# A change to a kernel

A Trainium2 kernel in raw Bass. Each change is traced through the code before it is run; then its result is given, and at the end why.

## The inputs

From the reference program:

~~~python
kernel_name = 'mk_adj_resnorm_d1_adj_r2_1f7e69'
_drawn_inputs = setup_inputs
def setup_inputs(seed: int=0):
    np.random.seed(seed)
    _w = jnp.asarray
    def _rec_inputs():
        import jax
        import jax.numpy as jnp
        _gk = jax.random.key(seed)
        x = -0.0001071 + 1.001 * jax.random.normal(jax.random.fold_in(_gk, 1), (8, 1500, 64), jnp.float32)
        _w = (1.0 + jnp.arange(1500, dtype=jnp.float32)) ** (-0.5)
        _w = _w / _w.mean()
        _pij = jnp.clip(0.0106667 * _w[:, None] * _w[None, :], 0.0, 1.0)
        _a = jax.random.uniform(jax.random.fold_in(_gk, 2), (8, 1500, 1500)) < _pij
        _af = _a.astype(jnp.float32)
        adj = _af
        return (x, adj)
    x, adj = _rec_inputs()
    def _L0_gnn_setup():
        import jax, jax.numpy as jnp
        import numpy as np
        B, N, F = (2, 1500, 64)
        H, OUT, ATT = (4, 16, 16)
        DENSITY = 0.01
        key = jax.random.key(seed)
        ks = jax.random.split(key, 6)
        h = jax.random.normal(ks[0], (B, N, F), dtype=jnp.float32)
        a = (jax.random.uniform(ks[1], (B, N, N)) < DENSITY).astype(jnp.float32)
        glorot = lambda k, shape: jax.random.uniform(k, shape, jnp.float32, -1.0, 1.0) * jnp.sqrt(6.0 / (shape[-2] + shape[-1]))
        kernel = glorot(ks[2], (H, F, OUT))
        attention_kernel = glorot(ks[3], (H, F, ATT))
        attention_kernel_2 = glorot(ks[4], (H, F, ATT))
        bias = jax.random.normal(ks[5], (1, 1, H, OUT), dtype=jnp.float32) * 0.01
        return {'h': h, 'a': a, 'kernel': kernel, 'attention_kernel': attention_kernel, 'attention_kernel_2': attention_kernel_2, 'bias': bias}
    _L0_gnn_all = _L0_gnn_setup()
    _L0_gnn_in = {k: v for k, v in _L0_gnn_all.items() if k in ('kernel', 'attention_kernel', 'attention_kernel_2', 'bias')}
    del _L0_gnn_all
    return {'x': x, 'adj': adj, 'L0_gnn_kernel': _L0_gnn_in['kernel'], 'L0_gnn_attention_kernel': _L0_gnn_in['attention_kernel'], 'L0_gnn_attention_kernel_2': _L0_gnn_in['attention_kernel_2'], 'L0_gnn_bias': _L0_gnn_in['bias']}
def setup_inputs(seed=0):
    import zlib
    import numpy as np
    out = dict(_drawn_inputs(seed))
    spreads = {}
    factors = {'L0_gnn_bias': 7.56}
    for name, (base, spread) in spreads.items():
        noise = np.random.default_rng([zlib.crc32(name.encode()), seed]).standard_normal(out[name].shape)
        drawn = base * np.exp(spread * noise) if base else spread * noise
        out[name] = jnp.asarray(drawn.astype(out[name].dtype))
    for name, factor in factors.items():
        out[name] = (out[name] * factor).astype(out[name].dtype)
    return out
~~~

## The kernel

This version passes the check below. Parts that the changes do not touch are left out, as marked.

~~~python
from contextlib import ExitStack
import concourse.bass as bass
from concourse import mybir
F32 = mybir.dt.float32
BF16 = mybir.dt.bfloat16
I32 = mybir.dt.int32
ALU = mybir.AluOpType
ACT = mybir.ActivationFunctionType
AX_X = mybir.AxisListType.X
P = 128
B, N, F, H, D = 8, 1500, 64, 4, 16
T = 125
NT = N // T
SJ = 4
W = SJ * T
NS = NT // SJ
NPAD = 1536
# ... lines 18 to 29 stand in the diff
KR = D * len(SELF_PART)
SAFE = 60.0
# ... lines 32 to 55 stand in the diff
            return ctx.enter_context(nc.sbuf_tensor(name, shape, dt))
        def sem(name):
            return ctx.enter_context(nc.semaphore(name))
# ... lines 59 to 62 left out
        head_sum = sb("head_sum", [P, 2 * H], F32)
        x_sb = [sb(f"x_sb{p}", [P, NT, F], F32) for p in range(2)]
        xT = sb("xT", [F, N], F32)
# ... lines 66 to 78 stand in the diff
        rden = sb("rden", [P, SJ * H], F32)
        ob = sb("ob", [P, SJ, HF], F32)
        yb = sb("yb", [P, SJ, HF], F32)
# ... lines 82 to 88 left out
        norm_t = sb("norm_t", [P, P], F32)
        flag_f = sb("flag_f", [P, 4], F32)
        safe = [sb(f"safe{p}", [1, 1], I32) for p in range(2)]
# ... lines 92 to 105 stand in the diff
        splits = sem("splits")
        stacks_in = sem("stacks_in")
        scored = sem("scored")
# ... lines 109 to 115 stand in the diff
        resid = sem("resid")
        squared = sem("squared")
        epi = sem("epi")
        mean_ready = sem("mean_ready")
        centered = sem("centered")
# ... lines 121 to 129 stand in the diff
        big_scored = sem("big_scored")
        big_read = sem("big_read")
        big_max = sem("big_max")
# ... lines 133 to 144 stand in the diff
            batch(0, 0, first=True)
            with eng.Fori(0, B // 2 - 1) as i:
                batch(2 * i + 1, 1)
                batch(2 * i + 2, 0)
            batch(B - 1, 1, last=True)
        @block.sync
        def _(sp):
# ... lines 152 to 168 stand in the diff
            sp.dma_start(w_proj[:, 0:HF].rearrange("f (h d) -> f h d", h=H),
                         w_self.rearrange("h f d -> f h d")).then_inc(weights_in, 16)
            sp.dma_start(w_proj[:, HF:2 * HF].rearrange("f (h d) -> f h d", h=H),
                         w_other.rearrange("h f d -> f h d")).then_inc(weights_in, 16)
            sp.dma_start(w_val[:, :].rearrange("f (h d) -> f h d", h=H),
# ... lines 174 to 193 stand in the diff
                             cent[par][0:T, :, :]).then_inc(stored[par], 16)
            def batch(b, par, first=False, last=False):
                sp.wait_ge(safe_ready, at(b, 1, 1))
# ... lines 197 to 284 stand in the diff
                pool.wait_ge(mean_ready, at(b, NS, st + 1))
                if st == 0:
                    pool.wait_ge(stored[par], (b - par) * 8 + 16)
                pool.tensor_tensor(rows, yb[0:T, :, :], mean[0:T, :].unsqueeze(2).broadcast_to([T, SJ, HF]),
                                   ALU.subtract).then_inc(centered, 1)
                pool.wait_ge(centered, at(b, NS, st + 1))
                pool.tensor_tensor(sq[0:T, :, :], rows, rows, ALU.mult).then_inc(squared, 1)
            def scale_rows(b, par):
# ... lines 293 to 327 stand in the diff
                    j = 6 * r + 2 * k
                    m = nc.tensor.transpose(misc[:, k * T:(k + 1) * T],
# ... lines 330 to 332 left out
            def proj_round(r, n):
                pe.wait_ge(misc_free, n)
                nc.tensor.matmul(misc[:, 0:W], w_proj[:, :], xT[:, r * W:(r + 1) * W],
                                 start=True, stop=True).then_inc(misc_full, 1)
            def vals_round(r, n):
                pe.wait_ge(misc_free, n)
                for c in range(8 * r, min(8 * r + 8, NT)):
                    m = nc.tensor.matmul(misc[0:T, (c - 8 * r) * HF:(c - 8 * r + 1) * HF], xT[:, c * T:(c + 1) * T],
                                         w_val[:, :], start=True, stop=True)
                m.then_inc(misc_full, 1)
# ... lines 343 to 351 stand in the diff
                m.then_inc(misc_full, 1)
            def prep_round(buf, r, n, split_done):
# ... lines 354 to 361 left out
            def out_round(n):
                pe.wait_ge(misc_free, n)
# ... lines 364 to 395 stand in the diff
                pe.wait_ge(expd, at(b, UB, BANKS))
                pe.sem_inc(gate, 1)
                with pe.Fori(0, NT) as t:
                    for h in range(H):
                        pe.wait_ge(big_read, at(b, MAXIMA, h) + t * H)
                        for k in range(NS):
                            m = nc.tensor.matmul(z[0:T, 3 * (h % 2) + k, 0:W],
                                                 self_st[par][0:KR, h, bass.ts(t, T)],
                                                 other_st[par][0:KR, h, k * W:(k + 1) * W], start=True, stop=True,
                                                 skip_group_check=True)
                        m.then_inc(big_scored, 1)
# ... lines 407 to 443 stand in the diff
                            pe.wait_ge(x_in, at(b, 16, 32))
                        prep_round(1 - par, n, use(b, PREP_PLACE[n]), at(b, SPLITS, 2 * SPLITS))
                    if u % UNITS == OUT_AT and not (first and u == OUT_AT):
# ... lines 447 to 455 stand in the diff
        def _(act):
            act.sem_inc(expd, BANKS)
# ... lines 458 to 474 stand in the diff
            dve.sem_inc(resid, 1)
# ... lines 476 to 482 stand in the diff
                    for k in range(2):
                        m = nc.vector.tensor_copy(
                            xT[:, 6 * T * r:6 * T * (r + 1)].rearrange("f (j k n) -> f j k n", k=2, n=T)[:, :, k, :],
                            misc[k * F:(k + 1) * F, 0:3 * T].rearrange("f (j n) -> f j n", n=T))
                    m.then_inc(misc_free, 1)
                elif r < PROJ_ROUNDS:
                    s0 = (r - XT_ROUNDS) * W
                    nc.vector.tensor_copy(proj[:, s0:s0 + W], misc[:, 0:W]).then_inc(misc_free, 1)
                elif r < VALS_ROUNDS:
                    c0 = 8 * (r - PROJ_ROUNDS)
                    c1 = min(c0 + 8, NT)
                    nc.vector.tensor_copy(vals[buf][0:T, c0:c1, :, 0:D],
                                          misc[0:T, 0:(c1 - c0) * HF].rearrange("p (c h d) -> p c h d", c=c1 - c0, h=H)
                                          ).then_inc(misc_free, 1)
                elif r == VALS_ROUNDS:
                    nc.vector.reduce_max(norm[0:T, 0:2 * H],
                                         misc[0:T, 0:NT * 2 * H].rearrange("p (c k) -> p k c", k=2 * H),
                                         axis=AX_X).then_inc(misc_free, 1)
# ... lines 501 to 514 left out
            def large_scores(b):
# ... lines 516 to 530 left out
                dve.wait_ge(big_max, at(b, MAXIMA + NT, MAXIMA + NT))
                nc.vector.tensor_scalar(tmp, mx, -BIG / 1024, None, ALU.is_gt).then_inc(big_parts, 1)
                dve.wait_ge(big_parts, at(b, PARTS, 1))
                nc.vector.scalar_tensor_tensor(tmp, mx, -1.0, tmp, ALU.mult, ALU.mult).then_inc(big_parts, 1)
                dve.wait_ge(big_parts, at(b, PARTS, 2))
                nc.vector.scalar_tensor_tensor(mx, tmp, 1.0 + GAIN, tmp, ALU.mult, ALU.min).then_inc(big_parts, 1)
                dve.wait_ge(big_turned, at(b, 1, 1))
                turned, left = z[0:MAXIMA, 0, 0:T], row_tmp[0:MAXIMA, 0:T]
                nc.vector.tensor_copy(max_part[0][:, :], turned).then_inc(big_parts, 1)
                dve.wait_ge(big_parts, at(b, PARTS, 4))
                nc.vector.tensor_tensor(left, turned, max_part[0][:, :], ALU.subtract).then_inc(big_parts, 1)
                dve.wait_ge(big_parts, at(b, PARTS, 5))
                nc.vector.tensor_copy(max_part[1][:, :], left).then_inc(big_parts, 1)
                dve.wait_ge(big_parts, at(b, PARTS, 6))
# ... lines 545 to 561 stand in the diff
                    nc.vector.tensor_scalar(den[0:T, :], summed[:, :, D], 1e-30, None, ALU.max).then_inc(epi, 1)
                elif step == 2:
                    dve.wait_ge(epi, at(b, 4 * NS, 4 * st + 1))
                    nc.vector.reciprocal(rden[0:T, :], den[0:T, :]).then_inc(epi, 1)
                elif step == 3:
                    dve.wait_ge(epi, at(b, 4 * NS, 4 * st + 2))
                    nc.vector.tensor_tensor(ob[0:T, :, :].rearrange("p j (h d) -> p (j h) d", d=D),
                                            summed[:, :, 0:D],
                                            rden[0:T, :].unsqueeze(2).broadcast_to([T, SJ * H, D]),
                                            ALU.mult).then_inc(misc_free, 1)
                elif step == 4:
                    dve.wait_ge(misc_free, misc_n + 1)
                    nc.vector.tensor_tensor(ob[0:T, :, :], ob[0:T, :, :],
                                            bias_rep[0:T, :].unsqueeze(1).broadcast_to([T, SJ, HF]),
                                            ALU.add).then_inc(epi, 1)
                elif step == 5:
                    dve.wait_ge(epi, at(b, 4 * NS, 4 * st + 3))
# ... lines 579 to 592 left out
            def inverse_root(step, b):
                v, y, t = var[0:T, :], rstd[0:T, :], nwt[0:T, :]
                dve.wait_ge(newton, at(b, NEWTON, NS + step))
                if step == 0:
                    nc.vector.tensor_scalar(v, v, 1.0 / HF, EPS, ALU.mult, ALU.add).then_inc(newton, 1)
# ... lines 598 to 600 left out
                elif step == 2:
                    dve.wait_ge(normed, at(b, 1, 1))
                    nc.vector.tensor_scalar(y.bitcast(I32), t.bitcast(I32), -1.0, float(0x5F3759DF),
                                            ALU.mult, ALU.add).then_inc(newton, 1)
                elif step % 3 == 0:
                    nc.vector.tensor_tensor(t, y, y, ALU.mult).then_inc(newton, 1)
                elif step % 3 == 1:
                    nc.vector.scalar_tensor_tensor(t, t, -0.5, v, ALU.mult, ALU.mult).then_inc(newton, 1)
# ... lines 609 to 617 stand in the diff
                dve.sem_inc(gate, 1)
                small = dve.value_load(safe[par][0:1, 0:1], min_val=0, max_val=1)
                with dve.If(small == 0):
                    large_scores(b)
                with dve.Else():
# ... lines 623 to 632 stand in the diff
                        finish(FINISH_AT.index(u % UNITS), k - 1, b, par,
                               use(b, (OUT_PLACE_LAST if last else OUT_PLACE)[k]))
# ... lines 635 to 640 stand in the diff
                inverse_root(step, B - 1)
_INS = ["x", "adj", "L0_gnn_kernel", "L0_gnn_attention_kernel", "L0_gnn_attention_kernel_2", "L0_gnn_bias"]
# ... lines 643 to 657 left out
~~~

## The check

Each version is built for the chip and then run in the instruction-level simulator with its race detector on. The run must end, and the outputs must be finite and agree with the reference within bounds. A version can fail by a data race, a semaphore race, a deadlock, NaN or inf, wrong values, a read of memory that it has not written, or a refusal by the build. The simulator fills memory that was never written with NaN and refuses most reads of bytes that still belong to an earlier tile. The race detector takes semaphore waits and drains, with what follows from them, as order. Queue order serves between TensorE's matmuls and transposes, except in the row-tile case below; on another engine it does not order a compute instruction's write after an earlier compute instruction's read, whatever the distance. It also counts as data races, when nothing orders them, two engines on one PSUM bank and 32-partition quadrant, reads included; two matmuls from different row tiles of one tiling mode into one bank and quadrant; and two Pool instructions in which different Q7 cores both read or both write the same 16 partitions, the cores being counted from each operand's start partition. A wait on an engine's compute instruction covers its earlier compute instructions. Most reads of SBUF or PSUM bytes last written under another tensor's name are refused, padding included.

## Change 1, to the kernel above

~~~diff
--- before.py
+++ after.py
@@ -18,12 +18,19 @@
 UNITS = H * NT
 UB = NS * UNITS
 BANKS = 6
-LEAD = 4
+PROBS = 4
+LOWS = 4
+VALUES_LAG = 12
+KINDS = "adedaede"
+LIFT_LAG = 3
+RELU_LEAD = 3
+COMBINE_LAG = 3
 HF = H * D
 OW = 32
 BIG = 2.0 ** 100
 GAIN = 4.0
-SCALE = 0.05
+LOW = 0.05
+HIGH = 0.25
 EPS = 1e-5
 SELF_PART = (0, 0, 1, 1, 0, 2)
 OTHER_PART = (0, 1, 0, 1, 2, 0)
@@ -32,24 +39,31 @@
 ROOT_STEPS = 3
 ROOT = 3 + 3 * ROOT_STEPS
 NEWTON = NS + ROOT - 1
-SPLITS = 6
+SPLITS = 6 * NS
 MAXIMA = NT * H
 PARTS = 7
-CONSTS = 13
-STACK_DMAS = 2 * H * len(SELF_PART)
+CONSTS = 10
+STACK_DMAS = 2 * len(SELF_PART)
 XT_ROUNDS = 2
 PROJ_ROUNDS = XT_ROUNDS + NS
 VALS_ROUNDS = PROJ_ROUNDS + 2
 PREP_ROUNDS = VALS_ROUNDS + 3
 ROUNDS = PREP_ROUNDS + NS
-PREP_AT = [26, 30, 34, 38, 42, 64, 68, 78, 82, 88]
-OUT_AT = 6
-FINISH_AT = (3, 9, 13, 15, 17, 19, 21, 23, 29)
-ROOT_AT = 33
+PREP_AT = [32, 36, 40, 44, 48, 52, 56, 80, 84, 88]
+OUT_AT = 16
+FINISH_AT = (7, 15, 17, 19, 21, 23, 25, 27, 37)
+CENTER_AT = 30
+ROOT_AT = 39
+SCALE_AT = 64
 _USES = [n for _, n in sorted([(u, n) for n, u in enumerate(PREP_AT)] + [(UNITS * k + OUT_AT, -1 - k) for k in range(NS)])]
 PREP_PLACE = [1 + _USES.index(k) for k in range(PREP_ROUNDS)]
 OUT_PLACE = [1 + _USES.index(-1 - k) for k in range(NS)]
 OUT_PLACE_LAST = [1, 2, 3]
+def kind(u):
+    return KINDS[u % len(KINDS)]
+def nth(kinds, u):
+    return sum(kind(v) in kinds for v in range(u + 1))
+A_UNITS, D_UNITS, E_UNITS = (nth(k, UB - 1) for k in "ade")
 def gat_layer(nc, x, adj, w_feat, w_self, w_other, bias, out):
     with ExitStack() as ctx:
         def sb(name, shape, dt):
@@ -66,13 +80,13 @@
         proj = sb("proj", [P, N], F32)
         rest = sb("rest", [P, N], F32)
         parts = [sb(f"part{k}", [P, N], BF16) for k in range(3)]
-        self_st = [sb(f"self_st{p}", [KR, H, N], BF16) for p in range(2)]
+        self_st = [sb(f"self_st{p}", [KR + 3, H, N], BF16) for p in range(2)]
         other_st = [sb(f"other_st{p}", [KR, H, NPAD], BF16) for p in range(2)]
         vals = [sb(f"vals{p}", [P, NT, H, OW], F32) for p in range(2)]
-        stage = sb("stage", [P, SJ, N], F32)
-        am1 = [sb(f"am1_{k}", [P, SJ, NPAD], BF16) for k in range(2)]
-        shift = sb("shift", [P, H, NT, T], BF16)
-        probs = sb("probs", [P, 3, H, W], F32)
+        edges = [sb(f"edges{k}", [P, SJ, NPAD], F32) for k in range(2)]
+        edge_w = sb("edge_w", [P, T], BF16)
+        probs = sb("probs", [P, PROBS, H, W], F32)
+        low = sb("low", [P, LOWS, W], F32)
         relu_dve = sb("relu_dve", [P, 2, W], F32)
         o_sb = sb("o_sb", [P, W], F32)
         den = sb("den", [P, SJ * H], F32)
@@ -92,14 +106,14 @@
         row_max = sb("row_max", [P, P], F32)
         row_tmp = sb("row_tmp", [P, P], F32)
         max_part = [sb(f"max_part{k}", [MAXIMA, T], BF16) for k in range(3)]
-        zero_row = sb("zero_row", [P, T], BF16)
+        shift_w = sb("shift_w", [KR + 3, P], BF16)
+        parts_dram = nc.dram_tensor("parts_dram", (3, P, N), BF16).ap()
         z = ctx.enter_context(nc.psum_tensor("z", [P, 6, 512], F32))
         numer = ctx.enter_context(nc.psum_tensor("numer", [P, 512], F32))
         misc = ctx.enter_context(nc.psum_tensor("misc", [P, 512], F32))
         weights_in = sem("weights_in")
         x_in = sem("x_in")
-        stage_in = [sem(f"stage_in{j}") for j in range(SJ)]
-        stage_free = sem("stage_free")
+        edges_in = [sem(f"edges_in{k}") for k in range(2)]
         consts = sem("consts")
         misc_full = sem("misc_full")
         misc_free = sem("misc_free")
@@ -109,7 +123,10 @@
         half = sem("half")
         leaky_act = sem("leaky_act")
         leaky_dve = sem("leaky_dve")
-        masked = sem("masked")
+        relu_large = sem("relu_large")
+        lifted = sem("lifted")
+        lifted_large = sem("lifted_large")
+        combined = sem("combined")
         expd = sem("expd")
         pv_done = sem("pv_done")
         numer_free = sem("numer_free")
@@ -121,9 +138,11 @@
         newton = sem("newton")
         rstd_ready = sem("rstd_ready")
         normed = sem("normed")
-        shift_ready = sem("shift_ready")
         pads = sem("pads")
-        am1_init = sem("am1_init")
+        ident_ready = sem("ident_ready")
+        vals_init = sem("vals_init")
+        edges_init = sem("edges_init")
+        parts_out = sem("parts_out")
         flag = sem("flag")
         safe_ready = sem("safe_ready")
         big_adj_in = sem("big_adj_in")
@@ -133,12 +152,13 @@
         big_turned = sem("big_turned")
         big_parts = sem("big_parts")
         shift_in = sem("shift_in")
-        shift_zeroed = sem("shift_zeroed")
         gate = sem("gate")
         stored = [sem(f"stored{p}") for p in range(2)]
         block = ctx.enter_context(nc.Block())
         def at(b, per, n):
             return b * per + n
+        def edges_count(b, par, st):
+            return (b - par) * (16 * NS // 2) + 16 * ((par * NS + st) // 2 + 1)
         def use(b, n):
             return b * ROUNDS + (PREP_ROUNDS - 1 + n)
         def batches(eng, batch):
@@ -152,17 +172,23 @@
             def load_x(b, buf):
                 sp.dma_start(x_sb[buf][0:T, :, :],
                              x[b, :, :].rearrange("(j p) f -> p j f", p=T)).then_inc(x_in, 16)
-            def load_adj(b, tile, j):
-                sp.dma_start(stage[0:T, j, :], adj[b, tile * T:(tile + 1) * T, :]).then_inc(stage_in[j], 16)
-            def stack(buf):
+            def load_edges(b, par, st):
+                sp.dma_start(edges[(par * NS + st) % 2][0:T, :, 0:N],
+                             adj[b, st * W:(st + 1) * W, :].rearrange("(j p) n -> p j n", p=T)
+                             ).then_inc(edges_in[(par * NS + st) % 2], 16)
+            def stack(buf, k, done, written):
+                sp.wait_ge(splits, done + (NS, 3 * NS, 6 * NS)[k])
+                sp.dma_start(parts_dram[k, :, :], parts[k][:, :]).then_inc(parts_out, 16)
+                sp.wait_ge(parts_out, written + 16 * (k + 1))
                 for g in range(len(SELF_PART)):
                     rows = slice(g * D, (g + 1) * D)
-                    for h in range(H):
-                        sp.dma_start(self_st[buf][rows, h, :],
-                                     parts[SELF_PART[g]][h * D:(h + 1) * D, :]).then_inc(stacks_in, 16)
-                        sp.dma_start(other_st[buf][rows, h, 0:N],
-                                     parts[OTHER_PART[g]][HF + h * D:HF + (h + 1) * D, :]).then_inc(stacks_in, 16)
-            sp.sem_inc(shift_zeroed, 16)
+                    if SELF_PART[g] == k:
+                        sp.dma_start(self_st[buf][rows, :, :],
+                                     parts_dram[k, 0:HF, :].rearrange("(h d) n -> d h n", h=H)).then_inc(stacks_in, 16)
+                    if OTHER_PART[g] == k:
+                        sp.dma_start(other_st[buf][rows, :, 0:N],
+                                     parts_dram[k, HF:2 * HF, :].rearrange("(h d) n -> d h n", h=H)
+                                     ).then_inc(stacks_in, 16)
             sp.sem_inc(stored[0], 16)
             sp.sem_inc(stored[1], 16)
             load_x(0, 0)
@@ -174,20 +200,18 @@
                          w_feat.rearrange("h f d -> f h d")).then_inc(weights_in, 16)
             sp.dma_start(bias_rep[:, :],
                          bias.rearrange("a b h d -> (a b) (h d)").broadcast_to([P, HF])).then_inc(weights_in, 16)
-            for j in range(SJ):
-                load_adj(0, j, j)
-            sp.wait_ge(splits, SPLITS - 1)
-            sp.wait_ge(consts, CONSTS)
-            stack(0)
-            def shift_rows(k):
-                return shift[T + k:T + k + 1, :, :, :].rearrange("p h j n -> p (h j) n")
-            def large_scores(b):
+            sp.wait_ge(edges_init, 1)
+            load_edges(0, 0, 0)
+            for k in range(3):
+                stack(0, k, 0, 0)
+            def large_scores(b, par):
                 with sp.Fori(0, NT) as t:
                     sp.wait_ge(big_read, at(b, MAXIMA, 1) + t * H)
                     sp.dma_start(rest[0:T, :], adj[b, bass.ts(t, T), :]).then_inc(big_adj_in, 16)
                 sp.wait_ge(big_parts, at(b, PARTS, PARTS))
                 for k in range(3):
-                    sp.dma_start(shift_rows(k), max_part[k][:, :]).then_inc(shift_in, 16)
+                    sp.dma_start(self_st[par][KR + k:KR + k + 1, :, :].rearrange("p h (j n) -> p (h j) n", n=T),
+                                 max_part[k][:, :]).then_inc(shift_in, 16)
             def store(b, par):
                 sp.wait_ge(normed, at(b, 1, 2))
                 sp.dma_start(out[b, :, :].rearrange("(j p) f -> p j f", p=T),
@@ -197,88 +221,76 @@
                 sp.sem_inc(gate, 1)
                 small = sp.value_load(safe[par][0:1, 0:1], min_val=0, max_val=1)
                 with sp.If(small == 0):
-                    large_scores(b)
+                    large_scores(b, par)
                 with sp.Else():
                     sp.sem_inc(big_adj_in, 16 * NT)
                     sp.sem_inc(shift_in, 16 * 3)
                 for st in range(NS):
+                    if first and st == 0:
+                        sp.wait_ge(edges_init, 2)
                     if not (last and st == NS - 1):
-                        for j in range(SJ):
-                            sp.wait_ge(stage_free, at(b, NT, st * SJ + j + SJ + 1))
-                            if st == NS - 1:
-                                load_adj(b + 1, j, j)
-                            else:
-                                load_adj(b, (st + 1) * SJ + j, j)
-                    if st == 1:
-                        if not last:
-                            sp.wait_ge(resid, at(b, NS, 1))
-                            load_x(b + 1, 1 - par)
-                            sp.wait_ge(splits, at(b, SPLITS, 2 * SPLITS - 1))
-                            stack(1 - par)
-                        if not first:
-                            store(b - 1, 1 - par)
+                        sp.wait_ge(expd, at(b, UB, st * UNITS + BANKS))
+                        if st == NS - 1:
+                            load_edges(b + 1, 1 - par, 0)
+                        else:
+                            load_edges(b, par, st + 1)
+                    if st == 0 and not last:
+                        sp.wait_ge(resid, at(b, NS, 1))
+                        load_x(b + 1, 1 - par)
+                        stack(1 - par, 0, at(b, SPLITS, SPLITS), at(b, 48, 48))
+                    if st == 0 and not first:
+                        store(b - 1, 1 - par)
+                    if st == 1 and not last:
+                        stack(1 - par, 1, at(b, SPLITS, SPLITS), at(b, 48, 48))
                 if last:
                     store(b, par)
                 else:
-                    with sp.If(small == 0):
-                        sp.wait_ge(masked, at(b, UB, UB + 1))
-                        sp.dma_start(shift[T:P, :, :, :].rearrange("p h j n -> p (h j) n"),
-                                     zero_row[0:3, :].unsqueeze(1).broadcast_to([3, MAXIMA, T])
-                                     ).then_inc(shift_zeroed, 16)
-                    with sp.Else():
-                        sp.sem_inc(shift_zeroed, 16)
+                    stack(1 - par, 2, at(b, SPLITS, SPLITS), at(b, 48, 48))
             batches(sp, batch)
             for p in range(2):
                 sp.wait_ge(stored[p], 16 * (B // 2) + 16)
         @block.gpsimd
         def _(pool):
-            pool.sem_inc(stage_free, SJ)
             pool.sem_inc(normed, 1)
             pool.memset(ident[:, :], 0.0).then_inc(consts, 1)
             pool.memset(head_sum[:, :], 1.0).then_inc(consts, 1)
-            pool.memset(shift[:, :, :, :], 0.0).then_inc(consts, 1)
-            for p in range(2):
-                pool.memset(vals[p][:, :, :, :], 0.0).then_inc(consts, 1)
-                pool.memset(other_st[p][:, :, N:NPAD], 0.0).then_inc(consts, 1)
-            pool.memset(zero_row[:, :], 0.0).then_inc(consts, 1)
-            pool.wait_ge(consts, 8)
+            pool.wait_ge(consts, 2)
             pool.affine_select(out=ident[:, :], in_=ident[:, :], compare_op=ALU.not_equal, fill=1.0, base=0,
-                               pattern=[[-1, P]], channel_multiplier=1).then_inc(consts, 1)
+                               pattern=[[-1, P]], channel_multiplier=1).then_inc(ident_ready, 1)
             pool.affine_select(out=head_sum[:, :], in_=head_sum[:, :], compare_op=ALU.is_ge, fill=0.0, base=0,
                                pattern=[[-D, 2 * H]], channel_multiplier=1).then_inc(consts, 1)
-            for p in range(2):
-                pool.memset(vals[p][:, :, :, D:D + 1], 1.0).then_inc(consts, 1)
-            pool.wait_ge(consts, 12)
+            pool.memset(edge_w[:, :], 0.0).then_inc(consts, 1)
+            pool.wait_ge(consts, 4)
             pool.affine_select(out=head_sum[:, :], in_=head_sum[:, :], compare_op=ALU.is_ge, fill=0.0, base=D - 1,
                                pattern=[[D, 2 * H]], channel_multiplier=-1).then_inc(consts, 1)
-            pool.affine_select(out=shift[:, :, :, :].rearrange("p h j n -> p (h j) n"),
-                               in_=shift[:, :, :, :].rearrange("p h j n -> p (h j) n"),
-                               compare_op=ALU.not_equal, fill=BIG, base=0, pattern=[[0, H * NT], [-1, T]],
-                               channel_multiplier=1).then_inc(shift_ready, 1)
+            pool.affine_select(out=edge_w[:, :], in_=edge_w[:, :], compare_op=ALU.not_equal, fill=BIG, base=0,
+                               pattern=[[-1, T]], channel_multiplier=1).then_inc(consts, 1)
+            pool.wait_ge(consts, 6)
+            pool.affine_select(out=edge_w[:, :], in_=edge_w[:, :], compare_op=ALU.not_equal, fill=-BIG, base=-T,
+                               pattern=[[0, T]], channel_multiplier=1).then_inc(consts, 1)
+            for p in range(2):
+                pool.memset(other_st[p][:, :, N:NPAD], 0.0).then_inc(consts, 1)
             for m in (norm, norm_t, row_max, row_tmp):
                 pool.memset(m[:, :], 0.0).then_inc(pads, 1)
-            pool.memset(am1[0][:, :, :], 1.0).then_inc(am1_init, 1)
-            pool.memset(am1[1][:, :, :], 1.0).then_inc(am1_init, 1)
-            pool.wait_ge(am1_init, 2)
-            def convert(buf, j):
-                pool.sem_inc(gate, 1)
-                pool.tensor_scalar(am1[buf][0:T, j, 0:N], stage[0:T, j, :], -1.0, 1.0,
-                                   ALU.add, ALU.mult).then_inc(stage_free, 1)
-            def split(done):
-                pool.sem_inc(gate, 1)
-                pool.tensor_scalar(parts[0][:, :], proj[:, :], 1.0, 0.0, ALU.mult, ALU.add).then_inc(splits, 1)
-                pool.wait_ge(splits, done + 1)
-                pool.tensor_tensor(rest[:, :], proj[:, :], parts[0][:, :], ALU.subtract).then_inc(splits, 1)
-                pool.wait_ge(splits, done + 2)
-                pool.sem_inc(gate, 1)
-                pool.tensor_scalar(parts[1][:, :], rest[:, :], 1.0, 0.0, ALU.mult, ALU.add).then_inc(splits, 1)
-                pool.wait_ge(splits, done + 3)
-                pool.tensor_tensor(rest[:, :], rest[:, :], parts[1][:, :], ALU.subtract).then_inc(splits, 1)
-                pool.wait_ge(splits, done + 4)
-                pool.sem_inc(gate, 1)
-                pool.tensor_scalar(parts[2][:, :], rest[:, :], 1.0, 0.0, ALU.mult, ALU.add).then_inc(splits, 1)
-                pool.wait_ge(splits, done + 5)
-                pool.tensor_tensor(rest[:, :], proj[:, :], proj[:, :], ALU.mult).then_inc(splits, 1)
+            pool.memset(shift_w[:, :], 1.0).then_inc(consts, 1)
+            pool.memset(edges[1][:, :, :], 1.0).then_inc(edges_init, 1)
+            def split(k, n):
+                cols = slice((k % NS) * W, (k % NS + 1) * W)
+                step = k // NS
+                if k >= NS:
+                    pool.wait_ge(splits, n + k - NS + 1)
+                if step in (0, 2, 5):
+                    src, dst = ((proj, parts[0]), None, (rest, parts[1]), None, None, (rest, parts[2]))[step]
+                    pool.sem_inc(gate, 1)
+                    pool.tensor_scalar(dst[:, cols], src[:, cols], 1.0, 0.0, ALU.mult, ALU.add).then_inc(splits, 1)
+                elif step == 1:
+                    pool.tensor_tensor(rest[:, cols], proj[:, cols], parts[0][:, cols],
+                                       ALU.subtract).then_inc(splits, 1)
+                elif step == 3:
+                    pool.tensor_tensor(rest[:, cols], rest[:, cols], parts[1][:, cols],
+                                       ALU.subtract).then_inc(splits, 1)
+                else:
+                    pool.tensor_tensor(proj[:, cols], proj[:, cols], proj[:, cols], ALU.mult).then_inc(splits, 1)
             def center(b, par, st):
                 buf = par if st >= 0 else 1 - par
                 rows = cent[buf][0:T, st % NS * SJ:(st % NS + 1) * SJ, :]
@@ -293,35 +305,24 @@
                 pool.wait_ge(rstd_ready, at(b, 1, 1))
                 pool.tensor_tensor(cent[par][0:T, :, :], cent[par][0:T, :, :],
                                    rstd[0:T, :].unsqueeze(2).broadcast_to([T, NT, HF]), ALU.mult).then_inc(normed, 1)
-            pool.wait_ge(misc_free, 1 + PROJ_ROUNDS)
-            split(0)
-            for j in range(SJ):
-                pool.wait_ge(stage_in[j], 16)
-                convert(0, j)
             def batch(b, par, first=False, last=False):
-                for st in range(NS):
-                    if not (last and st == NS - 1):
-                        pool.wait_ge(masked, at(b, UB, st * UNITS + 1))
-                        for j in range(SJ):
-                            pool.wait_ge(stage_in[j], at(b, 16 * NS, 16 * (st + 2)))
-                            convert((par * NS + st + 1) % 2, j)
-                    if not (first and st == 0):
-                        center(b, par, st - 1)
-                    if st == 0:
-                        if not last:
-                            pool.wait_ge(misc_free, use(b, PREP_PLACE[PROJ_ROUNDS - 1]) + 1)
-                            pool.wait_ge(stacks_in, at(b, 16 * STACK_DMAS, 16 * STACK_DMAS))
-                            split(at(b, SPLITS, SPLITS))
-                        if not first:
-                            scale_rows(b - 1, 1 - par)
+                if not first:
+                    center(b, par, -1)
+                if not last:
+                    pool.wait_ge(parts_out, at(b, 48, 48))
+                    for k in range(SPLITS):
+                        if k < NS:
+                            pool.wait_ge(misc_free, use(b, PREP_PLACE[XT_ROUNDS + k]) + 1)
+                        split(k, at(b, SPLITS, SPLITS))
+                if not first:
+                    scale_rows(b - 1, 1 - par)
+                for st in range(NS - 1):
+                    center(b, par, st)
             batches(pool, batch)
             center(B, 0, -1)
             scale_rows(B - 1, 1)
         @block.tensor
         def _(pe):
-            pe.sem_inc(masked, 1)
-            pe.wait_ge(consts, CONSTS)
-            pe.wait_ge(weights_in, 64)
             def xT_round(buf, r, n):
                 pe.wait_ge(misc_free, n)
                 for k in range(3):
@@ -343,9 +344,9 @@
             def norms_round(r, n, split_done):
                 pe.wait_ge(misc_free, n)
                 if r == 0:
-                    pe.wait_ge(splits, split_done)
+                    pe.wait_ge(splits, split_done - NS)
                     for c in range(NT):
-                        m = nc.tensor.matmul(misc[0:T, c * 2 * H:(c + 1) * 2 * H], rest[:, c * T:(c + 1) * T],
+                        m = nc.tensor.matmul(misc[0:T, c * 2 * H:(c + 1) * 2 * H], proj[:, c * T:(c + 1) * T],
                                              head_sum[:, :], start=True, stop=True)
                 else:
                     m = nc.tensor.transpose(misc[:, 0:P], (norm if r == 1 else norm_t)[:, :], ident[:, :])
@@ -364,32 +365,61 @@
                 for j in range(SJ):
                     m = nc.tensor.transpose(misc[0:T, j * P:(j + 1) * P], o_sb[:, j * T:(j + 1) * T], ident[:, :])
                 m.then_inc(misc_full, 1)
+            pe.wait_ge(ident_ready, 1)
             pe.wait_ge(x_in, 16)
             for r in range(PREP_ROUNDS):
+                if r == XT_ROUNDS:
+                    pe.wait_ge(weights_in, 64)
+                    pe.wait_ge(consts, CONSTS)
+                    pe.wait_ge(vals_init, 4)
                 prep_round(0, r, r + 1, SPLITS)
-            def scores(u, b, par, again=False):
+            def masks(u, par, start):
+                st, c = u // UNITS, (u // H) % NT
+                for j in range(SJ):
+                    tile = edges[(par * NS + st) % 2][0:T + 1, j, c * T:c * T + P].bitcast(BF16)
+                    m = nc.tensor.matmul(z[:, u % BANKS, j * T:(j + 1) * T],
+                                         tile.rearrange("p (n two) -> p n two", two=2)[:, :, 1],
+                                         edge_w[0:T + 1, :], start=start and j == 0, stop=not start,
+                                         skip_group_check=True)
+                return m
+            def scores(u, par, start, stop):
                 st, c, h = u // UNITS, (u // H) % NT, u % H
-                if not again:
-                    pe.wait_ge(expd, at(b, UB, u + 1))
-                m = nc.tensor.matmul(z[:, u % BANKS, 0:W], other_st[par][0:KR, h, c * T:c * T + P],
-                                     self_st[par][0:KR, h, st * W:(st + 1) * W], start=not again, stop=again,
-                                     skip_group_check=True)
-                if not again:
-                    m.then_inc(scored, 1)
-            def masks(u, b, par):
-                st, c, h = u // UNITS, (u // H) % NT, u % H
-                for j in range(SJ):
-                    m = nc.tensor.matmul(z[:, u % BANKS, j * T:(j + 1) * T],
-                                         am1[(par * NS + st) % 2][:, j, c * T:c * T + P],
-                                         shift[:, h, st * SJ + j, :], start=False, stop=True, skip_group_check=True)
-                m.then_inc(masked, 1)
+                return nc.tensor.matmul(z[:, u % BANKS, 0:W], other_st[par][0:KR, h, c * T:c * T + P],
+                                        self_st[par][0:KR, h, st * W:(st + 1) * W], start=start, stop=stop,
+                                        skip_group_check=True)
+            def unit(u, b, par, large):
+                if u % UNITS == 0:
+                    pe.wait_ge(edges_in[(par * NS + u // UNITS) % 2], edges_count(b, par, u // UNITS))
+                pe.wait_ge(expd, at(b, UB, u + 1))
+                if kind(u) == "a" or large and kind(u) == "e":
+                    scores(u, par, True, False).then_inc(scored, 1)
+                else:
+                    masks(u, par, True)
+                    scores(u, par, False, True).then_inc(scored, 1)
+            def lift(u, b, par, large):
+                st, h = u // UNITS, u % H
+                if kind(u) == "a":
+                    pe.wait_ge(leaky_act, at(b, A_UNITS, nth("a", u)))
+                elif kind(u) == "e":
+                    pe.wait_ge(relu_large, at(b, E_UNITS, nth("e", u)))
+                else:
+                    pe.wait_ge(leaky_dve, at(b, D_UNITS, nth("d", u)))
+                if kind(u) != "d":
+                    scores(u, par, False, False)
+                    m = masks(u, par, False)
+                if large:
+                    m = nc.tensor.matmul(z[:, u % BANKS, 0:W], shift_w[KR:KR + 3, :],
+                                         self_st[par][KR:KR + 3, h, st * W:(st + 1) * W],
+                                         start=False, stop=True, skip_group_check=True)
+                m.then_inc(lifted if kind(u) == "a" else lifted_large, 1)
             def values(t, b, par):
                 pe.wait_ge(expd, at(b, UB, H * (t + 1) + BANKS))
+                pe.wait_ge(combined, at(b, E_UNITS, nth("e", H * t + H - 1) + LOWS))
                 if t % NT == 0:
                     pe.wait_ge(numer_free, at(b, NS, t // NT + 1))
                 for h in range(H):
                     m = nc.tensor.matmul(numer[h * OW:(h + 1) * OW, 0:W], vals[par][0:T, t % NT, h, :],
-                                         probs[0:T, t % 3, h, :], start=t % NT == 0, stop=t % NT == NT - 1,
+                                         probs[0:T, t % PROBS, h, :], start=t % NT == 0, stop=t % NT == NT - 1,
                                          skip_group_check=True)
                 m.then_inc(pv_done, 1)
             def large_scores(b, par):
@@ -407,37 +437,18 @@
                 pe.wait_ge(big_parts, at(b, PARTS, 3))
                 nc.tensor.transpose(z[:, 0, 0:P], row_max[:, :], ident[:, :]).then_inc(big_turned, 1)
                 pe.wait_ge(big_parts, at(b, PARTS, PARTS))
-            def batch(b, par, first=False, last=False):
-                pe.wait_ge(stacks_in, at(b, 16 * STACK_DMAS, 16 * STACK_DMAS))
-                pe.wait_ge(safe_ready, at(b, 1, 1))
-                pe.sem_inc(gate, 1)
-                small = pe.value_load(safe[par][0:1, 0:1], min_val=0, max_val=1)
-                with pe.If(small == 0):
-                    large_scores(b, par)
-                with pe.Else():
-                    pe.sem_inc(big_scored, MAXIMA)
-                    pe.sem_inc(big_turned, 1)
-                for u in range(LEAD):
-                    scores(u, b, par)
+            LATE = -(VALUES_LAG // H)
+            def units(b, par, first, last, large):
                 for u in range(UB):
-                    if u == 0:
-                        pe.wait_ge(shift_in, at(b, 48, 48))
-                        pe.wait_ge(shift_zeroed, at(b, 16, 16))
-                    if u % UNITS == 0:
-                        pe.wait_ge(stage_free, at(b, NT, SJ + SJ * (u // UNITS + 1)))
-                    if u % 2 == 0:
-                        pe.wait_ge(leaky_act, at(b, UB // 2, u // 2 + 1))
-                        scores(u, b, par, again=True)
-                    else:
-                        pe.wait_ge(leaky_dve, at(b, UB // 2, u // 2 + 1))
-                    masks(u, b, par)
-                    if u + LEAD < UB:
-                        scores(u + LEAD, b, par)
-                    if u % H == 1:
-                        if u > H:
-                            values(u // H - 1, b, par)
+                    unit(u, b, par, large)
+                    if u >= LIFT_LAG and (large or kind(u - LIFT_LAG) == "a"):
+                        lift(u - LIFT_LAG, b, par, large)
+                    if u % H == 0:
+                        t = u // H + LATE
+                        if t >= 0:
+                            values(t, b, par)
                         elif not first:
-                            values(NS * NT - 1, b - 1, 1 - par)
+                            values(NS * NT + t, b - 1, 1 - par)
                     if u in PREP_AT and not last:
                         n = PREP_AT.index(u)
                         if n == 0:
@@ -447,9 +458,26 @@
                         k = u // UNITS
                         pe.wait_ge(numer_free, at(b, NS, k + 1))
                         out_round(use(b, (OUT_PLACE_LAST if last else OUT_PLACE)[k]))
-            pe.wait_ge(shift_ready, 1)
+                for u in range(UB - LIFT_LAG, UB):
+                    if large or kind(u) == "a":
+                        lift(u, b, par, large)
+            def batch(b, par, first=False, last=False):
+                pe.wait_ge(stacks_in, at(b, 16 * STACK_DMAS, 16 * STACK_DMAS))
+                pe.wait_ge(safe_ready, at(b, 1, 1))
+                pe.sem_inc(gate, 1)
+                small = pe.value_load(safe[par][0:1, 0:1], min_val=0, max_val=1)
+                with pe.If(small == 0):
+                    large_scores(b, par)
+                    pe.wait_ge(shift_in, at(b, 48, 48))
+                    units(b, par, first, last, large=True)
+                with pe.Else():
+                    pe.sem_inc(big_scored, MAXIMA)
+                    pe.sem_inc(big_turned, 1)
+                    pe.sem_inc(lifted_large, D_UNITS + E_UNITS)
+                    units(b, par, first, last, large=False)
             batches(pe, batch)
-            values(NS * NT - 1, B - 1, 1)
+            for t in range(LATE, 0):
+                values(NS * NT + t, B - 1, 1)
             pe.wait_ge(numer_free, at(B, NS, 1))
             out_round(use(B - 1, NS + 1))
         @block.scalar
@@ -458,17 +486,42 @@
             def relu(u, b):
                 bank = z[0:T, u % BANKS, 0:W]
                 act.wait_ge(scored, at(b, UB, u + 1))
-                nc.scalar.activation(bank, bank, ACT.Relu, scale=GAIN).then_inc(leaky_act, 1)
-            def batch(b, par, first=False, last=False):
-                relu(0, b)
-                for u in range(UB):
-                    if u % 2 == 0 and u + 2 < UB:
-                        relu(u + 2, b)
-                    act.wait_ge(masked, at(b, UB, u + 2))
+                nc.scalar.activation(bank, bank, ACT.Relu, scale=GAIN
+                                     ).then_inc(leaky_act if kind(u) == "a" else relu_large, 1)
+            def units(b, large):
+                for v in range(UB + RELU_LEAD):
+                    if v < UB and (kind(v) == "a" or large and kind(v) == "e"):
+                        relu(v, b)
+                    u = v - RELU_LEAD
+                    if u < 0:
+                        continue
+                    if kind(u) == "a":
+                        act.wait_ge(lifted, at(b, A_UNITS, nth("a", u)))
+                    elif large:
+                        act.wait_ge(lifted_large, at(b, D_UNITS + E_UNITS, nth("de", u)))
+                    elif kind(u) == "d":
+                        act.wait_ge(leaky_dve, at(b, D_UNITS, nth("d", u)))
+                    else:
+                        act.wait_ge(scored, at(b, UB, u + 1))
                     if u % H == 0:
                         act.wait_ge(pv_done, at(b, NS * NT, u // H + 1))
-                    nc.scalar.activation(probs[0:T, (u // H) % 3, u % H, :], z[0:T, u % BANKS, 0:W], ACT.Exp,
-                                         scale=SCALE).then_inc(expd, 1)
+                    bank, prob = z[0:T, u % BANKS, 0:W], probs[0:T, (u // H) % PROBS, u % H, :]
+                    if kind(u) == "e":
+                        nc.scalar.activation(prob, bank, ACT.Exp, scale=LOW if large else HIGH)
+                        e = nth("e", u)
+                        act.wait_ge(combined, at(b, E_UNITS, e))
+                        nc.scalar.activation(low[0:T, (e - 1) % LOWS, :], bank, ACT.Exp, scale=LOW).then_inc(expd, 1)
+                    else:
+                        nc.scalar.activation(prob, bank, ACT.Exp, scale=LOW).then_inc(expd, 1)
+            def batch(b, par, first=False, last=False):
+                act.wait_ge(safe_ready, at(b, 1, 1))
+                act.sem_inc(gate, 1)
+                small = act.value_load(safe[par][0:1, 0:1], min_val=0, max_val=1)
+                with act.If(small == 0):
+                    units(b, large=True)
+                with act.Else():
+                    act.sem_inc(relu_large, E_UNITS)
+                    units(b, large=False)
             batches(act, batch)
         @block.vector
         def _(dve):
@@ -476,7 +529,26 @@
             dve.sem_inc(big_read, 1)
             dve.sem_inc(misc_free, 1)
             dve.sem_inc(numer_free, 1)
-            dve.sem_inc(pv_done, 3)
+            dve.sem_inc(pv_done, PROBS)
+            dve.sem_inc(combined, LOWS)
+            def split(k):
+                cols = slice((k % NS) * W, (k % NS + 1) * W)
+                step = k // NS
+                if k >= NS:
+                    dve.wait_ge(splits, k - NS + 1)
+                if step in (0, 2, 5):
+                    src, dst = ((proj, parts[0]), None, (rest, parts[1]), None, None, (rest, parts[2]))[step]
+                    if step == 0:
+                        dve.wait_ge(misc_free, XT_ROUNDS + k + 2)
+                    nc.vector.tensor_copy(dst[:, cols], src[:, cols]).then_inc(splits, 1)
+                elif step == 1:
+                    nc.vector.tensor_tensor(rest[:, cols], proj[:, cols], parts[0][:, cols],
+                                            ALU.subtract).then_inc(splits, 1)
+                elif step == 3:
+                    nc.vector.tensor_tensor(rest[:, cols], rest[:, cols], parts[1][:, cols],
+                                            ALU.subtract).then_inc(splits, 1)
+                else:
+                    nc.vector.tensor_tensor(proj[:, cols], proj[:, cols], proj[:, cols], ALU.mult).then_inc(splits, 1)
             def take(buf, r, n, flags):
                 dve.wait_ge(misc_full, n)
                 if r < XT_ROUNDS:
@@ -545,17 +617,22 @@
                 nc.vector.tensor_tensor(max_part[2][:, :], left, max_part[1][:, :],
                                         ALU.subtract).then_inc(big_parts, 1)
             def leaky(u, b):
-                bank, v = z[0:T, u % BANKS, 0:W], u // 2
+                bank, n = z[0:T, u % BANKS, 0:W], nth("d", u)
                 dve.wait_ge(scored, at(b, UB, u + 1))
-                nc.vector.tensor_scalar(relu_dve[0:T, v % 2, :], bank, 0.0, GAIN,
+                nc.vector.tensor_scalar(relu_dve[0:T, n % 2, :], bank, 0.0, GAIN,
                                         ALU.max, ALU.mult).then_inc(half, 1)
-                dve.wait_ge(half, at(b, UB // 2, v + 1))
-                nc.vector.tensor_tensor(bank, bank, relu_dve[0:T, v % 2, :], ALU.add).then_inc(leaky_dve, 1)
+                dve.wait_ge(half, at(b, D_UNITS, n))
+                nc.vector.tensor_tensor(bank, bank, relu_dve[0:T, n % 2, :], ALU.add).then_inc(leaky_dve, 1)
+            def combine(u, b):
+                n = nth("e", u)
+                prob = probs[0:T, (u // H) % PROBS, u % H, :]
+                dve.wait_ge(expd, at(b, UB, BANKS + u + 1))
+                nc.vector.tensor_tensor(prob, prob, low[0:T, (n - 1) % LOWS, :], ALU.max).then_inc(combined, 1)
             def finish(step, st, b, par, misc_n):
                 buf, t0 = par if st >= 0 else 1 - par, st % NS * SJ
                 summed = misc[0:T, 0:SJ * P].rearrange("p (j c) -> p j c", c=OW)
                 if step == 0:
-                    dve.wait_ge(pv_done, at(b, NS * NT, (st + 1) * NT + 3))
+                    dve.wait_ge(pv_done, at(b, NS * NT, (st + 1) * NT + PROBS))
                     nc.vector.tensor_copy(o_sb[:, :], numer[:, 0:W]).then_inc(numer_free, 1)
                 elif step == 1:
                     dve.wait_ge(misc_full, misc_n)
@@ -609,9 +686,17 @@
                 else:
                     nc.vector.scalar_tensor_tensor(y, t, 1.5, y, ALU.add, ALU.mult
                                                    ).then_inc(rstd_ready if step == ROOT - 1 else newton, 1)
-            dve.wait_ge(consts, CONSTS)
+            nc.vector.memset(edges[0][:, :, :], 1.0).then_inc(edges_init, 1)
+            for p in range(2):
+                nc.vector.memset(vals[p][:, :, :, :], 0.0).then_inc(vals_init, 1)
+            dve.wait_ge(vals_init, 2)
+            for p in range(2):
+                nc.vector.memset(vals[p][:, :, :, D:D + 1], 1.0).then_inc(vals_init, 1)
             dve.wait_ge(pads, 4)
             for r in range(PREP_ROUNDS):
+                if r == VALS_ROUNDS:
+                    for k in range(SPLITS):
+                        split(k)
                 take(0, r, r + 1, 0)
             def batch(b, par, first=False, last=False):
                 dve.wait_ge(safe_ready, at(b, 1, 1))
@@ -623,10 +708,16 @@
                     dve.sem_inc(big_read, MAXIMA)
                     dve.sem_inc(big_max, MAXIMA + NT)
                     dve.sem_inc(big_parts, PARTS)
-                for u in range(1, UB, 2):
-                    leaky(u, b)
-                    if u - 3 in PREP_AT and not last:
-                        n = PREP_AT.index(u - 3)
+                for u in range(UB):
+                    if kind(u) == "d":
+                        leaky(u, b)
+                    if kind(u - COMBINE_LAG) == "e":
+                        if u >= COMBINE_LAG:
+                            combine(u - COMBINE_LAG, b)
+                        elif not first:
+                            combine(UB + u - COMBINE_LAG, b - 1)
+                    if u + 3 in PREP_AT and not last:
+                        n = PREP_AT.index(u + 3)
                         take(1 - par, n, use(b, PREP_PLACE[n]), at(b, 3, 3))
                     k = u // UNITS
                     if u % UNITS in FINISH_AT and not (first and k == 0):
@@ -635,6 +726,9 @@
                     if u - ROOT_AT in range(0, 2 * ROOT, 2) and not first:
                         inverse_root((u - ROOT_AT) // 2, b - 1)
             batches(dve, batch)
+            for u in range(UB - COMBINE_LAG, UB):
+                if kind(u) == "e":
+                    combine(u, B - 1)
             for step in range(len(FINISH_AT)):
                 finish(step, -1, B, 0, use(B - 1, NS + 1))
             for step in range(ROOT):
~~~

### Trace

**1. The diff in order.**
- Constants: SPLITS = 6·3 = 18, CONSTS = 10, STACK_DMAS = 12. LEAD goes. PREP_AT, OUT_AT and FINISH_AT move. KINDS "adedaede" gives A/D/E_UNITS = 36/54/54.
- Buffers: `stage`, `am1`, `shift`, `zero_row` go. `edges[2]`, `edge_w`, `low`, `shift_w`, `parts_dram` come; `probs` gets 4 slots and `self_st` KR+3 rows.
- Semaphores: `edges_in[2]`, `lifted`, `lifted_large`, `relu_large`, `combined`, `ident_ready`, `vals_init`, `edges_init`, `parts_out`.
- SP: edges are loaded per stage; stacks go through DRAM.
- Pool: new constants and a column-wise split; no conversion.
- PE: masks from the high halves of fp32 edges; units, lifts, values lagging by 12.
- ACT: a branch on `safe`, two exps for "e" units.
- DVE: prologue split, edge and vals memsets, combine.

**2. Constants.** `consts` gets 2 memsets, the head_sum select and edge_w memset (4), two selects (6), the -BIG select (7), two `other_st` pads (9) and `shift_w` (10). CONSTS matches. The `wait_ge(consts, 6)` stands between the two edge_w selects. `vals_init` reaches 4 on DVE alone, with a wait at 2 between overlapping memsets.

**3. Space.** Removed: 24000+24576+12000+250 = 60826 bytes per partition. Added: 49152+250+8000+8000+256 = 65658. Growth is 4832. The nameable buffers come to about 203,000 bytes against about 212,800 usable, so space is not the likely failure; omitted lines bar an exact total.

**4. Split and norms.** For k ≥ 3, split waits for its own k-3 predecessor, which also covers earlier work on that engine. Squares are k = 12..14, increments 13..15. The norms wait is `split_done - NS`: 18-3 = 15 at first, 33 in batch 0. Both fit. DVE makes increments 1..18; Pool's batch waits `parts_out` 48, reached only after `stack(0, 2)` waited splits 18. So the two producers of `splits` are ordered.

**5. Is `parts_dram` overwritten while stack DMAs still read it?** SP waits only on the writing DMA. The next write waits for Pool's split, which waits `misc_free` after a projection take of that batch. PE supplied that round after `wait_ge(stacks_in, ...)` for all 12 stack DMAs. The chain orders the reads first.

**6. Masks.** An edge is fp32 1.0, whose high half, index 1, is bf16 1.0. Rows 0..124 times BIG plus row 125 times -BIG gives 0 or -BIG. Row 125 and columns 1500..1535 come from the 1.0 memsets; the last slice ends at 1503. The start on j = 0 clears the bank's bits; j = 1..3 overwrite, then scores add. This is how the Trainium skill's PSUM page describes one `first_mm` per bank. For "a", relu is written in place where bits are set, and the lift adds score and mask. For "e", max(exp(.25z), exp(.05z)) is the same leaky function.

**7. Bank and slot reuse.** `unit(u)` waits expd u+1, meaning exp(u-6) with 6 initial counts. Exp at a new t waits pv_done t+1, values t-4 with 4 initial. The e-th low write waits for combine e-4. `values(11)` at PE u = 56 waits for combines through unit 47; combine(47) is at DVE u = 50. `relu_dve` alternates, and the next unit's `half` wait covers the earlier add.

**8. Do DVE takes three units ahead of PE deadlock?** The first is at DVE u = 29 against PE u = 32. PE needs exp(26) and, in the large path, the lift of unit 29; leaky work through 29 is already issued. At DVE 55, finish step 0 waits for PE's values at 56, which needs exp(50) and combine(47). At 63 it waits for the out round at 64. These advance. Across batches, units 141 and 143 are combined at DVE u = 0 and 2 of the next batch; PE needs them at u = 8. The `resid` increment line is not shown.

**9. Misc counts.** After the prologue `misc_free` is 11; `use(0, 2)` = 11. Batch 0 makes 12 uses, so batch 1 starts at 23 = `use(1, 1)`. These agree.

**10. Edge counts.** Buffer order over two batches is 0,1,0,1,0,1. `edges_count` gives 16, 16, 32, 32, 48, 48, then 48 more per pair. Each reload waits for all exps of the stage that last used the buffer, which follow its mask matmuls.

**11. Who meets `edges_init` at 1?** DVE opens with
`nc.vector.memset(edges[0][:, :, :], 1.0).then_inc(edges_init, 1)`.
Pool ends its constants with
`pool.memset(edges[1][:, :, :], 1.0).then_inc(edges_init, 1)`.
SP does `sp.wait_ge(edges_init, 1)` and then `load_edges(0, 0, 0)`, which fills edges[0]. The value 1 can come from either engine. Is Pool's increment held behind DVE's? Pool's printed prologue waits only on `consts`, which Pool alone increments. DVE waits on `pads`, from Pool, only after its memset, and that wait does not cover the later edges[1] memset. Is Pool's increment held behind SP's wait? Nothing in Pool's prologue waits on SP.

So SP may pass on Pool's count while edges[0] is still being memset, and the DMA then collides with it. The Trainium skill's overview says engines run their own streams and synchronise only through semaphores; Pool's longer list ahead of the memset is timing, not order. The later `sp.wait_ge(edges_init, 2)` is sound, since both are needed, but it comes after the first load.

**12. Other shared semaphores.** `pv_done` has DVE's 4 initial counts, but PE's increments follow `combined`, whose DVE initial counts come after them. `expd` is ACT's alone; `combined` is DVE's. `lifted_large` and `relu_large` each have one engine. None repeats step 11.

**13. Weighing.** Masks, counts, rings and the early DVE takes trace through. The fault is the wait for 1 on a semaphore that two unordered engines increment, in the prologue on every run. With the usual timing DVE's memset finishes first and the values would be right, so the ambiguous wait is what should be reported, with a data race on edges[0] as the consequence on another schedule. The forecast is a semaphore race.

Verdict before the run: it fails with a semaphore race (chance of passing: 7 in 100).

### Result

The version failed with a semaphore race.

~~~text
SemaphoreRace: SP (I-60) waits for semaphore $131 edges_init >= 1, which can be met by DVE (I-20692) (incremented it to 1) and also by Pool (I-512) (incremented it to 2): on hardware the wait may pass after either.
~~~

## Trying a fix

Step 11 found this fault. SP's `edges_init >= 1`, on semaphore $131, should mean DVE's `edges[0]` memset (I-20692), but Pool's `edges[1]` memset (I-512) raises the same count. Each buffer needs its own semaphore, which also keeps the first load independent of Pool.

~~~diff
--- before.py
+++ after.py
@@ -142,5 +142,5 @@
         ident_ready = sem("ident_ready")
         vals_init = sem("vals_init")
-        edges_init = sem("edges_init")
+        edges_init = [sem(f"edges_init{k}") for k in range(2)]
         parts_out = sem("parts_out")
         flag = sem("flag")
@@ -201,5 +201,5 @@
             sp.dma_start(bias_rep[:, :],
                          bias.rearrange("a b h d -> (a b) (h d)").broadcast_to([P, HF])).then_inc(weights_in, 16)
-            sp.wait_ge(edges_init, 1)
+            sp.wait_ge(edges_init[0], 1)
             load_edges(0, 0, 0)
             for k in range(3):
@@ -228,5 +228,5 @@
                 for st in range(NS):
                     if first and st == 0:
-                        sp.wait_ge(edges_init, 2)
+                        sp.wait_ge(edges_init[1], 1)
                     if not (last and st == NS - 1):
                         sp.wait_ge(expd, at(b, UB, st * UNITS + BANKS))
@@ -274,5 +274,5 @@
                 pool.memset(m[:, :], 0.0).then_inc(pads, 1)
             pool.memset(shift_w[:, :], 1.0).then_inc(consts, 1)
-            pool.memset(edges[1][:, :, :], 1.0).then_inc(edges_init, 1)
+            pool.memset(edges[1][:, :, :], 1.0).then_inc(edges_init[1], 1)
             def split(k, n):
                 cols = slice((k % NS) * W, (k % NS + 1) * W)
@@ -687,5 +687,5 @@
                     nc.vector.scalar_tensor_tensor(y, t, 1.5, y, ALU.add, ALU.mult
                                                    ).then_inc(rstd_ready if step == ROOT - 1 else newton, 1)
-            nc.vector.memset(edges[0][:, :, :], 1.0).then_inc(edges_init, 1)
+            nc.vector.memset(edges[0][:, :, :], 1.0).then_inc(edges_init[0], 1)
             for p in range(2):
                 nc.vector.memset(vals[p][:, :, :, :], 0.0).then_inc(vals_init, 1)
~~~

Each initialisation semaphore now has one producer and one increment, so SP's first load follows DVE's memset and its second load follows Pool's. PE meets both buffers only through `edges_in`, hence after those waits. One more semaphore is used and no SBUF. The main risk is a second fault hidden by the first, among the lagged combines, the split through DRAM or the unprinted lines; the traced counts favour a pass. Chance of passing: 74 in 100.

The patched version passed the check.

The pass confirms that giving each `edges` memset its own semaphore removes the reported ambiguity, and that no second fault stops the check; the patched version was not run on a chip. This cures the fault: SP's first load follows DVE's memset and still need not wait for Pool's. Nothing of the change is given up, and no other printed place needs mending. The data race on `edges[0]` that step 11 infers was never reported by a run.

## Why change 1 failed

The rule comes from the message: a wait for a count must not be meetable by an increment other than those it is meant to count. An increment that the wait does not count is safe when it is ordered after the wait, or after the increments that the wait counts. Pool's increment was ordered after neither. Before the change nothing was at risk: Pool alone incremented `am1_init` and waited for the full 2, and `stage` was loaded without a memset.

A chip could be harmed: if Pool's memset finished first, the edge DMA and DVE's memset could write `edges[0]` together, and ones could replace adjacency entries. DVE's memset comes early and Pool's after a long list, so this is possible rather than likely; not run.

The trace in hindsight. The forecast of the trace was right, by the right cause, and step 11 decided it. Step 13's expectation that DVE finishes first agrees with the message, where DVE makes the count 1.

Recounted, and holding: SPLITS 18, CONSTS 10, A/D/E_UNITS 36/54/54, growth 65658 − 60826 = 4832, `use(0, 2)` = 11, `use(1, 1)` = 23.

Step 3 left the space total open because of omitted lines, and step 8 left the unseen `resid` increment; the patched version, which differs from the failing one only in `edges_init`, settles both for the build and the simulator.

To carry over. When one semaphore is incremented by two engines, 1 at a time, check every wait below the full count: unless each increment that the wait does not count is ordered after the wait or after the increments that it counts, the count does not say which work has finished.
